# A change to a kernel

A Trainium2 kernel in raw Bass. Each change is traced through the code before it is run; then its result is given, and at the end why.

## The inputs

From the reference program:

~~~python
kernel_name = 'mk_adj_preln_d2_adj_r2_33d497'
_drawn_inputs = setup_inputs
def setup_inputs(seed: int=0):
    np.random.seed(seed)
    _w = jnp.asarray
    def _rec_inputs():
        import jax
        import jax.numpy as jnp
        _gk = jax.random.key(seed)
        x = -0.0005207 + 1.001 * jax.random.normal(jax.random.fold_in(_gk, 1), (8192, 128), jnp.float32)
        _a = jax.random.bernoulli(jax.random.fold_in(_gk, 2), 0.000244141, (8192, 8192))
        _a = jnp.logical_or(_a, jnp.swapaxes(_a, -1, -2))
        _a = jnp.logical_or(_a, jnp.eye(8192, dtype=bool))
        _af = _a.astype(jnp.float32)
        _af = _af * jax.random.uniform(jax.random.fold_in(_gk, 3), (8192, 8192), jnp.float32, 0.05, 1)
        adj = _af
        return (x, adj)
    x, adj = _rec_inputs()
    def _L0_gnn_setup():
        import jax, jax.numpy as jnp
        import numpy as np
        N = 8192
        F_IN = 128
        F_OUT = 128
        key = jax.random.key(seed)
        k1, k2, k3, k4 = jax.random.split(key, 4)
        x = jax.random.normal(k1, (N, F_IN), dtype=jnp.float32)
        adj = jax.random.uniform(k2, (N, N), dtype=jnp.float32)
        bound = 1.0 / np.sqrt(2 * F_IN)
        W = jax.random.uniform(k3, (F_OUT, 2 * F_IN), minval=-bound, maxval=bound, dtype=jnp.float32)
        b = jax.random.uniform(k4, (F_OUT,), minval=-bound, maxval=bound, dtype=jnp.float32)
        return {'x': x, 'adj': adj, 'W': W, 'b': b}
    _L0_gnn_all = _L0_gnn_setup()
    _L0_gnn_in = {k: v for k, v in _L0_gnn_all.items() if k in ('W', 'b')}
    del _L0_gnn_all
    def _L1_gnn_setup():
        import jax, jax.numpy as jnp
        import numpy as np
        N = 4096
        D = 128
        key = jax.random.key(seed)
        kx, ka, kw1, kw2 = jax.random.split(key, 4)
        x = jax.random.normal(kx, (N, D), dtype=jnp.float32)
        A = jax.random.uniform(ka, (N, N), dtype=jnp.float32)
        s = 0.05
        W1 = jax.random.normal(kw1, (D, D), dtype=jnp.float32) * s
        b1 = jnp.zeros((D,), dtype=jnp.float32)
        W2 = jax.random.normal(kw2, (D, D), dtype=jnp.float32) * s
        b2 = jnp.zeros((D,), dtype=jnp.float32)
        return {'x': x, 'A': A, 'W1': W1, 'b1': b1, 'W2': W2, 'b2': b2}
    _L1_gnn_all = _L1_gnn_setup()
    _L1_gnn_in = {k: v for k, v in _L1_gnn_all.items() if k in ('W1', 'b1', 'W2', 'b2')}
    del _L1_gnn_all
    return {'x': x, 'adj': adj, 'L0_gnn_W': _L0_gnn_in['W'], 'L0_gnn_b': _L0_gnn_in['b'], 'L1_gnn_W1': _L1_gnn_in['W1'], 'L1_gnn_b1': _L1_gnn_in['b1'], 'L1_gnn_W2': _L1_gnn_in['W2'], 'L1_gnn_b2': _L1_gnn_in['b2']}
def setup_inputs(seed=0):
    import zlib
    import numpy as np
    out = dict(_drawn_inputs(seed))
    spreads = {'L1_gnn_b1': (0.0, 0.1), 'L1_gnn_b2': (0.0, 0.1)}
    factors = {}
    for name, (base, spread) in spreads.items():
        noise = np.random.default_rng([zlib.crc32(name.encode()), seed]).standard_normal(out[name].shape)
        drawn = base * np.exp(spread * noise) if base else spread * noise
        out[name] = jnp.asarray(drawn.astype(out[name].dtype))
    for name, factor in factors.items():
        out[name] = (out[name] * factor).astype(out[name].dtype)
    return out
~~~

## The kernel

This version passes the check below. Parts that the changes do not touch are left out, as marked.

~~~python
from collections import namedtuple
from contextlib import ExitStack
import concourse.bass as bass
from concourse import mybir
F32 = mybir.dt.float32
F32R = mybir.dt.float32r
BF16 = mybir.dt.bfloat16
ALU = mybir.AluOpType
ACT = mybir.ActivationFunctionType
P = 128
N = 8192
F = 128
R = 1024
CHUNKS = N // R
BANK = 512
HALVES = R // BANK
SLABS = R // P
PER_TILE = 1
TILES = SLABS // PER_TILE
DEPTH = 4
TILES_OF_ROWS = CHUNKS * TILES
HALF = SLABS // 2
EPS = 1e-5
LEAD_ONLY, SHARED, SIDE_ONLY, EXTRA = "lead", "shared", "side", "extra"
Block = namedtuple("Block", "chunk rows j n kind g_needed extras extra_rows slab")
LEAD = (0, 1, 0)
SIDE = (1, 0)
LATE = 2
EARLY = 2 * CHUNKS + CHUNKS // 2
FETCHED = CHUNKS - 2
def plan():
    chunks = []
# ... lines 33 to 61 left out
def has_side(runs):
    return any(blk[-1] == SHARED for _, blocks in runs for blk in blocks)
ON_SIDE = CHUNKS
def places(blk, sweep):
    if blk.kind == SHARED:
        return 0, 2
    g = LEAD[sweep] if blk.kind == LEAD_ONLY else SIDE[sweep]
    return g, g + 1
def straight_blocks(c):
    return 2 * CHUNKS if c == 0 else CHUNKS if c == 2 else 2 if c < 2 * CHUNKS else 1
LATE_STATS = {5: range(0, 3), 6: range(3, 6), 7: range(6, SLABS)}
LATE_NORM = {11: range(0, 2), 12: range(2, 4), 13: range(4, 5), 14: range(5, 6), 15: range(6, SLABS)}
HALF_CHUNK = range(SLABS // 2), range(SLABS // 2, SLABS)
def ln_unit(i):
    return i + 1
def ln1_unit(c):
    return CHUNKS + 1 + c
UNITS = 2 * CHUNKS + 1
def splits_rows(blk):
    return blk.chunk <= 2 * CHUNKS and not (blk.chunk == 0 and blk.rows == 1)
def rows_split(blk):
    return blk.n // 2 if blk.chunk == 0 else blk.n + -CHUNKS
STATS_AT = {1: 0, 2: 1, 3: 2, 5: 3, 6: 4, 7: 5, 9: 6, 10: 7}
NORM_AT = {5: 0, 6: 1, 8: 2, 9: 3, 10: 4, 11: 5, 12: 6, 13: 7}
PAIR = 2 * SLABS
BY_HALVES = 3
LAST_PIECES = [slice(0, R // 2)], [slice(R // 2, R * 3 // 4), slice(R * 3 // 4, R)]
WARM_UP = 14
SECOND_STATS = {5: range(0, 2), 6: range(2, 4), 7: range(4, 6), 8: range(6, SLABS)}
SECOND_NORM = {11: range(0, 2), 12: range(2, 4), 13: range(4, 6), 14: range(6, 7), 15: range(7, SLABS)}
def g_count(sweep, j, kind):
    which = sweep + (kind != LEAD_ONLY)
    if which == 0:
        return ln_unit(j) + 1
    if which == 1:
        return ln1_unit(j) + 1
    return UNITS + CHUNKS - j
def build(nc, adj_t, x_rows, consts, out_rows):
    chunks = plan()
# ... lines 101 to 103 left out
    extras_before = [0]
# ... lines 105 to 107 left out
    final = len(chunks) - 1
    def ends_with_extra(c):
        return c != 1 and chunks[c][2][-1][1][-1][-1] == EXTRA
    lead_ends = starts[1:]
# ... lines 112 to 128 left out
    with ExitStack() as ctx:
        def sb(name, shape, dt=F32):
            return ctx.enter_context(nc.sbuf_tensor(name, shape, dt))
        def psum(name, shape):
            return ctx.enter_context(nc.psum_tensor(name, shape, F32))
        def sem(name):
            return ctx.enter_context(nc.semaphore(name))
        x1_dram = nc.dram_tensor("x1_rows", [CHUNKS, P, R], F32, kind="Internal").ap()
        lead_acc = psum("lead_acc", [P, 2, R])
        side_acc = psum("side_acc", [P, R])
        work_ps = psum("work_ps", [P, R])
        h_all = sb("h_all", [P, 2, N])
        part = sb("part", [P, N])
# ... lines 142 to 147 left out
        s_buf = sb("s_buf", [P, R])
        o_buf = sb("o_buf", [P, 2, R])
# ... lines 150 to 161 left out
        eps_set = sem("eps_set")
        identity_set = sem("identity_set")
        tile_loaded = [sem(f"tile_loaded{v}") for v in range(TILES)]
        high_ready = sem("high_ready")
        g_high_ready = sem("g_high_ready")
        g_rest_ready = sem("g_rest_ready")
        rest_ready = sem("rest_ready")
        slab_used = sem("slab_used")
        first_half_summed = sem("first_half_summed")
        half_loaded = [sem(f"half_loaded{q}") for q in range(2)]
        rows_loaded = [sem(f"rows_loaded{i}") for i in range(CHUNKS)]
        x1_stored = [sem(f"x1_stored{p}") for p in range(2)]
        x1_back = [sem(f"x1_back{i}") for i in range(FETCHED)]
        early_loaded = [sem(f"early_loaded{v}") for v in range(TILES)]
        stats_ready = sem("stats_ready")
        var_ready = sem("var_ready")
        dev_ready = sem("dev_ready")
        inv_ready = sem("inv_ready")
        shift_ready = sem("shift_ready")
# ... lines 181 to 187 left out
        sum_ready = sem("sum_ready")
        applied = sem("applied")
        applied_saved = sem("applied_saved")
        side_saved = sem("side_saved")
        extra_saved = sem("extra_saved")
        out_ready = sem("out_ready")
        out_stored = [sem(f"out_stored{p}") for p in range(2)]
        last_out_ready = sem("last_out_ready")
        last_out_stored = sem("last_out_stored")
        block = ctx.enter_context(nc.Block())
        def cols(half):
            return slice(half * BANK, (half + 1) * BANK)
        def weights(q):
            return consts_sb[:, q * F:(q + 1) * F]
        w_self, w_layer = weights(0), [weights(1), weights(2), weights(3)]
        def bias_rows(sweep):
            return weights(4 + sweep).unsqueeze(1).to_broadcast([P, SLABS, F])
        def by_slab(rows):
            return rows.rearrange("p (s f) -> p s f", f=F)
        early_tiles = [h_all[:, 1, (CHUNKS - PER_TILE * (v + 1)) * R:(CHUNKS - PER_TILE * v) * R].rearrange(
            "p (s r) -> p s r", r=R) for v in range(TILES)]
        def slab_of(blk, u):
            tile = early_tiles[u // PER_TILE] if blk.chunk == EARLY else a_ring[:, u // PER_TILE]
            return tile[:, u % PER_TILE]
        def x1_place(c):
            i = chunks[c][1]
            return h_all[:, 0, chunk_cols(i + 2)] if i < FETCHED else x_buf[:, i % 2]
        def last_block(c):
            return SLABS * (starts[c + 1] - starts[c] - 1)
        def chunk_cols(i):
            return slice(i * R, (i + 1) * R)
        def slab_cols(s):
            return slice(s * F, (s + 1) * F)
        def side_chunks(c):
            return sum(1 for k, (_, _, runs) in enumerate(chunks[:c]) if has_side(runs) and k != ON_SIDE - 1)
        def run_chunk(eng, c, one_block):
            sweep, _, runs = chunks[c]
            n, extras = starts[c], extras_before[c]
            extra_rows = None
            for count, blocks in runs:
                t = 0
                while t < count and (n - starts[c] < straight_blocks(c) or count - t == 1
                                     or blocks[0][-1] == SIDE_ONLY):
                    for rows, d_rows, j, dj, kind in blocks:
                        rows += d_rows * t
                        one_block(Block(c, rows, j + dj * t, n, kind, g_count(sweep, j, kind) + abs(dj) * t,
                                        extras, extra_rows, (n - starts[c]) * SLABS))
                        n, extras = n + 1, extras + (kind == EXTRA)
                        extra_rows = rows if kind == EXTRA else None
                    t += 1
                if t == count:
                    continue
                per_turn = sum(blk[-1] == EXTRA for blk in blocks)
                with eng.Fori(0, count - t) as k:
                    for q, (rows, d_rows, j0, dj, kind) in enumerate(blocks):
                        if d_rows:
                            rows = k + (rows + t)
                        j = j0 if dj == 0 else k + (j0 + t) if dj > 0 else k * -1 + (j0 - t)
                        needed = g_count(sweep, j0, kind)
                        one_block(Block(c, rows, j, k * len(blocks) + (n + q), kind,
                                        k + (needed + t) if dj else needed,
                                        k + extras if per_turn else extras, extra_rows, None))
                        extras += kind == EXTRA
                        extra_rows = rows if kind == EXTRA else None
                n += (count - t) * len(blocks)
                extras += (count - t - 1) * per_turn
        @block.sync
        def _(sp):
            def load_block(blk):
                if blk.chunk == EARLY:
                    return
                for v in range(TILES):
                    if blk.chunk > 0 or blk.slab > 0:
                        last = 2 if blk.chunk == EARLY + 1 else 1
                        sp.wait_ge(rest_ready, blk.n * SLABS + (PER_TILE * (v + 1) - SLABS * last))
                    if blk.chunk == 0 and blk.slab == 0 and v < 2:
                        continue
                    sp.dma_start(a_ring[:, v], adj_t[bass.ds(blk.rows * TILES_OF_ROWS + blk.j * TILES + v, 1)].rearrange(
                        "o p s r -> p (o s) r")).then_inc(tile_loaded[v], 16)
            for q in range(2):
                sp.dma_start(x_raw[:, cols(q)], x_rows[0, :, cols(q)]).then_inc(half_loaded[q], 16)
            sp.dma_start(a_ring[:, 0], adj_t[0]).then_inc(tile_loaded[0], 16)
            sp.wait_ge(half_loaded[0], 16)
            sp.dma_start(a_ring[:, 1], adj_t[1]).then_inc(tile_loaded[1], 16)
            sp.wait_ge(tile_loaded[0], 16)
            for c in range(len(chunks)):
                run_chunk(sp, c, load_block)
            pieces = [*LAST_PIECES[0], *LAST_PIECES[1]]
            for k, piece in enumerate(pieces):
                sp.wait_ge(last_out_ready, k + 1)
                sp.dma_start(out_rows[chunks[final][1], :, piece], o_buf[:, final % 2, piece]
                             ).then_inc(last_out_stored, 16)
            sp.wait_ge(last_out_stored, 16 * len(pieces))
        @block.gpsimd
        def _(pool):
            nc.gpsimd.memset(eps_col[:], EPS).then_inc(eps_set, 1)
            nc.gpsimd.memset(identity[:], 0.0).then_inc(identity_set, 1)
            pool.wait_ge(identity_set, 1)
            nc.gpsimd.affine_select(out=identity[:], in_=identity[:], compare_op=ALU.not_equal, fill=1.0,
                                    base=0, pattern=[[-1, P]], channel_multiplier=1).then_inc(identity_set, 1)
            pool.wait_ge(tile_loaded[0], 16)
            pool.dma_start(x_raw[:, chunk_cols(1)], x_rows[1]).then_inc(rows_loaded[1], 16)
            pool.wait_ge(slab_used, 1)
            pool.dma_start(consts_sb[:], consts).then_inc(consts_loaded, 16)
            for i in range(2, CHUNKS):
                pool.wait_ge(slab_used, max(PAIR * (i - 2) - 7, 4))
                pool.dma_start(x_raw[:, chunk_cols(i)], x_rows[i]).then_inc(rows_loaded[i], 16)
            for i in range(CHUNKS):
                pool.wait_ge(applied_saved, i + 1)
                pool.dma_start(x1_dram[i], x_buf[:, i % 2]).then_inc(x1_stored[i % 2], 16)
            for p in range(2):
                pool.wait_ge(x1_stored[p], 16 * (CHUNKS // 2))
            for j in reversed(range(1, CHUNKS)):
                pool.wait_ge(slab_used, SLABS * (freed[j] + 1))
                if j >= 2:
                    pool.dma_start(h_all[:, 0, chunk_cols(j)], x1_dram[j - 2]).then_inc(x1_back[j - 2], 16)
                for v in (CHUNKS - 1 - j,) if j > 1 else (CHUNKS - 2, CHUNKS - 1):
                    pool.dma_start(early_tiles[v], adj_t[chunks[EARLY][1] * TILES_OF_ROWS + v]
                                   ).then_inc(early_loaded[v], 16)
            for c in range(2 * CHUNKS, final):
                pool.wait_ge(out_ready, c - 2 * CHUNKS + 1)
                pool.dma_start(out_rows[chunks[c][1]], o_buf[:, c % 2]).then_inc(out_stored[c % 2], 16)
            for p in range(2):
                pool.wait_ge(out_stored[p], 16 * len(range(2 * CHUNKS + p, final, 2)))
        @block.scalar
        def _(act):
            def deviation(k, slabs):
                act.wait_ge(var_ready, k + 1)
                nc.scalar.activation(dev[:, k % 2, slabs.start:slabs.stop],
                                     mean_var[:, k % 2, slabs.start:slabs.stop, 1], ACT.Sqrt, bias=eps_col[:, 0:1]
                                     ).then_inc(dev_ready, 1)
            def norm_rows(k, out, rows, slabs, last):
                act.wait_ge(shift_ready, k + 1)
                for s in slabs:
                    a = nc.scalar.activation(out[:, slab_cols(s)], rows[:, slab_cols(s)], ACT.Relu,
                                             bias=shift[:, s:s + 1], scale=inv[:, s:s + 1])
                if s == last:
                    a.then_inc(h_ready, 1)
            def norm_x(k, i, slabs, last=SLABS - 1):
                norm_rows(k, h_all[:, 0, chunk_cols(i)], x_raw[:, chunk_cols(i)], slabs, last)
            def norm_x1(c, slabs):
                norm_rows(ln1_unit(c), h_all[:, 1, chunk_cols(c)], x_buf[:, c % 2], slabs, SLABS - 1)
            def save_turned(i):
                act.wait_ge(turned, i + 1)
                if i >= 2:
                    act.wait_ge(self_product, i - 1)
                nc.scalar.activation(o_buf[:, i % 2], work_ps[:], ACT.Copy).then_inc(turned_saved, 1)
            def save_self(i):
                act.wait_ge(self_product, i + 1)
                nc.scalar.activation(base[:, chunk_cols(i)], side_acc[:], ACT.Copy).then_inc(self_saved, 1)
            def save_sum(c):
                act.wait_ge(slab_used, SLABS * lead_ends[c])
                if c:
                    act.wait_ge(applied, c)
                acc = side_acc[:] if c == ON_SIDE else lead_acc[:, c % 2]
                nc.scalar.activation(s_buf[:], acc, ACT.Copy).then_inc(sum_ready, 1)
            def split_block(blk):
                a, b = places(blk, chunks[blk.chunk][0])
                for u in range(SLABS):
                    if u % PER_TILE == 0:
                        if blk.chunk == EARLY:
                            act.wait_ge(early_loaded[u // PER_TILE], 16)
                        else:
                            act.wait_ge(tile_loaded[u // PER_TILE], blk.n * 16 + (16 if blk.chunk < EARLY else 0))
                    if blk.chunk > 0 or blk.slab > 0 or u >= DEPTH:
                        act.wait_ge(slab_used, blk.n * SLABS + (u + 1 - DEPTH))
                    nc.scalar.activation(a_high[:, u % DEPTH], slab_of(blk, u), ACT.Copy).then_inc(high_ready, 1)
                    if u % HALF == 0 and splits_rows(blk):
                        if blk.chunk == 0 and blk.slab == 0:
                            if u == 0:
                                norm_x(0, 0, HALF_CHUNK[0], HALF - 1)
                            act.wait_ge(h_ready, u // HALF + 1)
                        elif u == 0:
                            act.wait_ge(h_ready, blk.g_needed)
                        nc.scalar.activation(
                            g_high[:, a:b, u:u + HALF].rearrange("p g s f -> p g (s f)"),
# ... lines 364 to 367 left out
            def save_side(c):
                sweep, i, runs = chunks[c]
                if has_side(runs) and c != ON_SIDE - 1:
                    act.wait_ge(slab_used, SLABS * (starts[c + 1] - ends_with_extra(c)))
                    if sweep == 0:
                        act.wait_ge(base_ready, c + 1)
                    else:
                        act.wait_ge(sum_ready, c + 1)
                    nc.scalar.activation(part[:, chunk_cols(i)], side_acc[:], ACT.Copy).then_inc(side_saved, 1)
            def relu(c):
                act.wait_ge(applied_saved, c + 1)
                nc.scalar.activation(h_all[:, 0, chunk_cols(chunks[c][1])], o_buf[:, c % 2], ACT.Relu
                                     ).then_inc(h_ready, 1)
            def steps_after(c, slab):
                if c == 0:
                    b, u = slab // PAIR, slab % PAIR
                    if b == 0:
                        if u == 0:
                            deviation(1, HALF_CHUNK[1])
                        if 2 <= u <= 3:
                            norm_x(1, 0, range(2 * u, 2 * u + 2))
                        if u == 10:
                            deviation(2, range(SLABS))
                        if u in SECOND_NORM:
                            norm_x(2, 1, SECOND_NORM[u])
                    elif b + 1 < CHUNKS:
                        if u == 1:
                            deviation(ln_unit(b + 1), range(SLABS))
                        if u in NORM_AT:
                            norm_x(ln_unit(b + 1), b + 1, range(NORM_AT[u], NORM_AT[u] + 1))
                    if u == 7:
                        save_turned(b)
                    if u == (14 if b < CHUNKS - 1 else 12):
                        save_self(b)
                    if slab == SLABS * lead_ends[0] + 3:
                        save_sum(0)
                elif c < CHUNKS:
                    if slab == 3:
                        save_sum(c - 1)
                    if c == 2:
                        if slab == 1:
                            deviation(ln1_unit(0), range(SLABS))
                        if 4 <= slab <= 11:
                            norm_x1(0, range(slab - 4, slab - 3))
                        if slab == 21:
                            deviation(ln1_unit(1), range(SLABS))
                        if 22 <= slab <= 23:
                            norm_x1(1, HALF_CHUNK[slab - 22])
                    else:
                        if slab == 5:
                            save_side(c - 1)
                        if slab == 13:
                            deviation(ln1_unit(c - 1), range(SLABS))
                        if 14 <= slab <= 15:
                            norm_x1(c - 1, HALF_CHUNK[slab - 14])
                    if c == CHUNKS - 1:
                        late = slab - late_slab
                        if late == 3:
                            save_sum(c)
                        if late == 9:
                            deviation(ln1_unit(c), range(SLABS))
                        if late in LATE_NORM:
                            norm_x1(c, LATE_NORM[late])
                else:
                    if c == ON_SIDE + 1 and slab == 3:
                        save_sum(ON_SIDE)
                    if slab == 5 and not ends_with_extra(c - 1):
                        save_side(c - 1)
                    if CHUNKS < c <= 2 * CHUNKS and slab == (14 if ends_with_extra(c - 1) else 6):
                        relu(c - 1)
                    if ends_with_extra(c) and slab == last_block(c) + 5:
                        save_side(c)
            act.wait_ge(eps_set, 1)
            nc.scalar.activation(table_ready[:], eps_col[:], ACT.Sqrt)
            deviation(0, HALF_CHUNK[0])
            for c in range(len(chunks)):
                run_chunk(act, c, split_block)
        @block.vector
        def _(dve):
            def slab_stats(k, rows, slabs, last=SLABS - 1):
                if slabs.start == 0 and k:
                    dve.wait_ge(var_ready, k)
                for s in slabs:
                    bn = nc.vector.bn_stats(stats[:, s], rows[:, slab_cols(s)])
                if s == last:
                    bn.then_inc(stats_ready, 1)
            def variance(k, slabs):
                dve.wait_ge(stats_ready, k + 1)
                if k >= 2:
                    dve.wait_ge(dev_ready, k - 1)
                for s in slabs:
                    bn = nc.vector.bn_aggr(mean_var[:, k % 2, s], stats[:, s])
                bn.then_inc(var_ready, 1)
            def row_shift(k, slabs):
                some = slice(slabs.start, slabs.stop)
                if k:
                    dve.wait_ge(h_ready, k)
                dve.wait_ge(dev_ready, k + 1)
                nc.vector.reciprocal(inv[:, some], dev[:, k % 2, some]).then_inc(inv_ready, 1)
                dve.wait_ge(inv_ready, k + 1)
                nc.vector.scalar_tensor_tensor(out=shift[:, some], in0=mean_var[:, k % 2, some, 0], scalar=-1.0,
                                               in1=inv[:, some], op0=ALU.mult, op1=ALU.mult
                                               ).then_inc(shift_ready, 1)
            def x1_stats(c, slabs):
                dve.wait_ge(applied_saved, c + 1)
                slab_stats(ln1_unit(c), x_buf[:, c % 2], slabs)
            def x_stats(i, slabs):
                if slabs.start == 0:
                    dve.wait_ge(rows_loaded[i], 16)
                slab_stats(ln_unit(i), x_raw[:, chunk_cols(i)], slabs)
            def base_plus_x(i):
                dve.wait_ge(self_saved, i + 1)
                nc.vector.tensor_tensor(base[:, chunk_cols(i)], base[:, chunk_cols(i)], x_raw[:, chunk_cols(i)], ALU.add
                                        ).then_inc(base_has_x, 1)
            def add_base_bias(i):
                dve.wait_ge(base_has_x, i + 1)
                if i == 0:
                    dve.wait_ge(consts_loaded, 16)
                rows = by_slab(base[:, chunk_cols(i)])
                nc.vector.tensor_tensor(rows, rows, bias_rows(0), ALU.add).then_inc(base_ready, 1)
            def first_output(c):
                dve.wait_ge(applied, c + 1)
                if c >= 2:
                    dve.wait_ge(x1_stored[c % 2], 16 * (c // 2))
                nc.vector.tensor_tensor(x_buf[:, c % 2], work_ps[:], base[:, chunk_cols(c)], ALU.add
                                        ).then_inc(applied_saved, 1)
            def split_block(blk):
                a, b = places(blk, chunks[blk.chunk][0])
                for u in range(SLABS):
                    dve.wait_ge(high_ready, blk.n * SLABS + (u + 1))
                    nc.vector.tensor_tensor(a_rest[:, u % DEPTH], slab_of(blk, u),
                                            a_high[:, u % DEPTH].bitcast(F32), ALU.subtract).then_inc(rest_ready, 1)
                    if u % HALF == 0 and splits_rows(blk):
                        dve.wait_ge(g_high_ready, rows_split(blk) * 2 + (u // HALF + 1))
                        nc.vector.tensor_tensor(
                            g_rest[:, a:b, u:u + HALF].rearrange("p g s f -> p g (s f)"),
                            h_all[:, a:b, bass.ds(blk.j * R + u * F, HALF * F)],
                            g_high[:, a:b, u:u + HALF].rearrange("p g s f -> p g (s f)").bitcast(F32),
                            ALU.subtract).then_inc(g_rest_ready, 1)
                    if blk.slab is not None:
                        steps_after(blk.chunk, blk.slab + u)
                    if u == 3 and blk.extra_rows is not None:
                        save_extra(blk.extra_rows, blk.chunk, blk.n, blk.extras)
            def finish_sum(c, some=slice(0, R)):
                sweep, i, _ = chunks[c]
                if c == final and some == cols(0):
                    dve.wait_ge(first_half_summed, 1)
                else:
                    dve.wait_ge(slab_used, SLABS * lead_ends[c])
                dve.wait_ge(applied, c)
                acc = lead_acc[:, c % 2, some]
                if sweep == 1 and i <= 1:
                    nc.vector.tensor_copy(s_buf[:, some], acc).then_inc(sum_ready, 1)
                else:
                    dve.wait_ge(side_saved, side_chunks(CHUNKS) if sweep == 1 else side_chunks(2 * CHUNKS))
                    if sweep == 2:
                        dve.wait_ge(extra_saved, extras_before[-1])
                    nc.vector.tensor_tensor(s_buf[:, some], acc, part[:, chunk_cols(i)][:, some], ALU.add
                                            ).then_inc(sum_ready, 1)
            def add_bias(c):
                dve.wait_ge(applied, c + 1)
                if c < 2 * CHUNKS + 2:
                    if c >= CHUNKS + 2:
                        dve.wait_ge(h_ready, UNITS + c - CHUNKS - 1)
                else:
                    dve.wait_ge(out_stored[c % 2], 16 * (c // 2 - CHUNKS))
                nc.vector.tensor_tensor(by_slab(o_buf[:, c % 2]), by_slab(work_ps[:]), bias_rows(chunks[c][0]), ALU.add
                                        ).then_inc(applied_saved, 1)
            def relu_plus_x1(c, some=slice(0, R), late=0):
                dve.wait_ge(applied_saved, c + 1 + late)
                if chunks[c][1] < FETCHED:
                    dve.wait_ge(x1_back[chunks[c][1]], 16)
                return nc.vector.scalar_tensor_tensor(out=o_buf[:, c % 2, some], in0=o_buf[:, c % 2, some], scalar=0.0,
                                                      in1=x1_place(c)[:, some], op0=ALU.max, op1=ALU.add)
            def save_extra(rows, c, n, number):
                dve.wait_ge(slab_used, n * SLABS)
                where = part[:, bass.ds(rows * R, R)]
                if c == CHUNKS + 1:
                    nc.vector.tensor_copy(where, work_ps[:]).then_inc(extra_saved, 1)
                else:
                    dve.wait_ge(side_saved, side_chunks(c))
                    dve.wait_ge(extra_saved, number + -1)
                    nc.vector.tensor_tensor(where, work_ps[:], where, ALU.add).then_inc(extra_saved, 1)
            def steps_after(c, slab):
                if c == 0:
# ... lines 553 to 584 left out
                elif c < CHUNKS:
# ... lines 586 to 615 left out
                    if c == CHUNKS - 1:
# ... lines 617 to 621 left out
                        if late == 7:
                            variance(ln1_unit(c), range(SLABS))
                        if late == 9:
                            row_shift(ln1_unit(c), range(SLABS))
                elif c > CHUNKS:
                    if slab == 2 and not ends_with_extra(c - 1) and c - 1 != ON_SIDE:
                        finish_sum(c - 1)
                    if ends_with_extra(c) and slab == last_block(c) + 3:
                        finish_sum(c)
                    if slab == 8 and ends_with_extra(c - 1):
                        save_extra(CHUNKS - 1, c - 1, starts[c], extras_before[c])
                    if slab == (13 if ends_with_extra(c - 1) else 5):
                        add_bias(c - 1)
                    if slab == (7 if c == final else 6) and c > 2 * CHUNKS:
                        relu_plus_x1(c - 1).then_inc(out_ready, 1)
            dve.wait_ge(half_loaded[0], 16)
            slab_stats(0, x_raw[:, chunk_cols(0)], HALF_CHUNK[0], HALF - 1)
            variance(0, HALF_CHUNK[0])
            dve.wait_ge(half_loaded[1], 16)
            slab_stats(1, x_raw[:, chunk_cols(0)], HALF_CHUNK[1])
            row_shift(0, HALF_CHUNK[0])
            variance(1, HALF_CHUNK[1])
            for c in range(len(chunks)):
                run_chunk(dve, c, split_block)
            for half in range(HALVES):
                finish_sum(final, cols(half))
            for half in range(HALVES):
                out = o_buf[:, final % 2, cols(half)]
                dve.wait_ge(applied, final + 1 + half)
                if half == 0:
                    dve.wait_ge(out_stored[final % 2], 16 * (final // 2 - CHUNKS))
                nc.vector.tensor_tensor(by_slab(out), by_slab(work_ps[:, cols(half)]),
                                        bias_rows(2)[:, 0:HALF], ALU.add).then_inc(applied_saved, 1)
                for piece in LAST_PIECES[half]:
                    relu_plus_x1(final, piece, half).then_inc(last_out_ready, 1)
        @block.tensor
        def _(pe):
            def turn(i):
                pe.wait_ge(h_ready, ln_unit(i) + 1)
                if i:
                    pe.wait_ge(turned_saved, i)
                for s in range(SLABS):
                    mm = nc.tensor.transpose(work_ps[:, s * P:(s + 1) * P],
                                             h_all[:, 0, i * R + s * F:i * R + (s + 1) * F], identity[:])
                mm.then_inc(turned, 1)
            def by_weights(out, turned_rows, w, slabs=range(SLABS)):
                for s in slabs:
                    mm = nc.tensor.matmul(out[:, slab_cols(s)], turned_rows[:, s * P:(s + 1) * P], w,
                                          start=True, stop=True)
                return mm
            def self_term(i):
                pe.wait_ge(turned_saved, i + 1)
                if i == 0:
                    pe.wait_ge(consts_loaded, 16)
                if i:
                    pe.wait_ge(self_saved, i)
                by_weights(side_acc, o_buf[:, i % 2], w_self).then_inc(self_product, 1)
            def apply_weights(c):
                pe.wait_ge(sum_ready, c + 1)
                if c:
                    pe.wait_ge(applied_saved, c)
                else:
                    pe.wait_ge(turned_saved, CHUNKS)
                if extras_before[c + 1]:
                    pe.wait_ge(extra_saved, extras_before[c + 1])
                by_weights(work_ps, s_buf, w_layer[chunks[c][0]]).then_inc(applied, 1)
            PRODUCTS = (g_high, a_high), (g_high, a_rest), (g_rest, a_high)
            def wait_for(blk, u, w, a):
                new_rows = u % HALF == 0 and splits_rows(blk)
                if (w, a) == (g_high, a_high):
                    pe.wait_ge(high_ready, blk.n * SLABS + (u + 1))
                    if new_rows:
                        pe.wait_ge(g_high_ready, rows_split(blk) * 2 + (u // HALF + 1))
                elif a is a_rest:
                    pe.wait_ge(rest_ready, blk.n * SLABS + (u + 1))
                elif new_rows:
                    pe.wait_ge(g_rest_ready, rows_split(blk) * 2 + (u // HALF + 1))
            def product_block(blk):
                c = blk.chunk
# ... lines 701 to 703 left out
                if c == ON_SIDE:
                    accs = [(LEAD[1], side_acc[:], False)]
                elif c == 0:
                    accs = [(LEAD[0], lead_acc[:, blk.rows], blk.slab == SLABS * blk.rows)]
                elif blk.kind == LEAD_ONLY:
                    accs = [(LEAD[sweep], lead_acc[:, c % 2], opens_lead)]
                elif blk.kind == SHARED:
                    accs = [(LEAD[sweep], lead_acc[:, c % 2], opens_lead), (SIDE[sweep], side_acc[:], opens_side)]
                elif blk.kind == SIDE_ONLY:
                    accs = [(SIDE[sweep], side_acc[:], False)]
                else:
                    accs = [(SIDE[sweep], work_ps[:], True)]
                if opens_lead and c >= 2:
                    pe.wait_ge(sum_ready, c - 1)
                if opens_side:
                    if side_chunks(c):
                        pe.wait_ge(side_saved, side_chunks(c))
                    else:
                        pe.wait_ge(self_saved, CHUNKS)
                if blk.kind == EXTRA:
                    pe.wait_ge(h_ready, blk.g_needed)
                    if c > CHUNKS + 1:
                        pe.wait_ge(extra_saved, blk.extras)
                for u in range(SLABS):
                    if c == final and u >= SLABS - BY_HALVES:
                        continue
                    for w, a in PRODUCTS:
                        wait_for(blk, u, w, a)
                        for g, acc, opens in accs:
                            for half in range(HALVES):
                                mm = nc.tensor.matmul(
                                    acc[:, cols(half)], w[:, g, u], a[:, u % DEPTH, cols(half)],
                                    start=opens and u == 0 and (w, a) == (g_high, a_high),
                                    stop=False, skip_group_check=True)
                    mm.then_inc(slab_used, 1)
                    if blk.slab is not None:
                        steps_after(c, blk.slab + u)
                if c == final:
                    last_slabs(blk, lead_acc[:, c % 2], LEAD[sweep])
            def last_slabs(blk, acc, g):
                for half in range(HALVES):
                    for u in range(SLABS - BY_HALVES, SLABS):
                        for w, a in PRODUCTS:
                            if half == 0:
                                wait_for(blk, u, w, a)
                            mm = nc.tensor.matmul(acc[:, cols(half)], w[:, g, u], a[:, u % DEPTH, cols(half)],
                                                  start=False, stop=False, skip_group_check=True)
                        if half == 1:
                            mm.then_inc(slab_used, 1)
                    if half == 0:
                        mm.then_inc(first_half_summed, 1)
            def steps_after(c, slab):
                if c == 0:
                    b, u = slab // PAIR, slab % PAIR
                    if u == 2:
                        turn(b)
                    if u == (10 if b < CHUNKS - 1 else 7):
                        self_term(b)
                    if slab == SLABS * lead_ends[0] + 1:
                        apply_weights(0)
                elif c < CHUNKS:
                    if slab == 2:
                        apply_weights(c - 1)
                    if c == CHUNKS - 1 and slab == late_slab + 1:
                        apply_weights(c)
                elif c > CHUNKS:
                    if slab == (10 if ends_with_extra(c - 1) else 2):
                        apply_weights(c - 1)
            pe.wait_ge(identity_set, 2)
            pe.wait_ge(var_ready, 1)
            for _ in range(WARM_UP):
                nc.tensor.matmul(work_ps[:, 0:P], identity[:], identity[:], start=True, stop=True)
            for c in range(len(chunks)):
                run_chunk(pe, c, product_block)
            for half in range(HALVES):
                pe.wait_ge(sum_ready, final + 1 + half)
                if half == 0:
                    pe.wait_ge(applied_saved, final)
                by_weights(work_ps, s_buf, w_layer[2], HALF_CHUNK[half]).then_inc(applied, 1)
def kernel(x, adj, L0_gnn_W, L0_gnn_b, L1_gnn_W1, L1_gnn_b1, L1_gnn_W2, L1_gnn_b2):
    import numpy as np
    import concourse.bacc as bacc
    from concourse.bass_utils import run_bass_kernel_spmd
    adj_t = np.asarray(adj).reshape(CHUNKS, R, TILES_OF_ROWS, PER_TILE, P).transpose(0, 2, 4, 3, 1)
    adj_t = adj_t.reshape(CHUNKS * TILES_OF_ROWS, P, PER_TILE, R)
    w0_t = np.asarray(L0_gnn_W).T
    biases = np.concatenate([np.asarray(b) for b in (L0_gnn_b, L1_gnn_b1, L1_gnn_b2)])
    arrays = {
        "adj_t": adj_t,
        "x_rows": np.asarray(x).reshape(CHUNKS, SLABS, P, F).transpose(0, 2, 1, 3).reshape(CHUNKS, P, R),
        "consts": np.concatenate([w0_t[:F], w0_t[F:], np.asarray(L1_gnn_W1), np.asarray(L1_gnn_W2),
                                  np.broadcast_to(biases, (P, 3 * F))], axis=1),
    }
    arrays = {k: np.ascontiguousarray(v) for k, v in arrays.items()}
    nc = bacc.Bacc("TRN2", target_bir_lowering=False, num_devices=1)
    ins = [nc.dram_tensor(f"in_{k}", v.shape, mybir.dt.from_np(v.dtype), kind="ExternalInput").ap()
           for k, v in arrays.items()]
    out_rows = nc.dram_tensor("out_rows", [CHUNKS, P, R], F32, kind="ExternalOutput").ap()
    build(nc, *ins, out_rows)
    r = run_bass_kernel_spmd(nc, [{f"in_{k}": v for k, v in arrays.items()}], core_ids=[0])
    out = r.results[0]["out_rows"].reshape(CHUNKS, P, SLABS, F).transpose(0, 2, 1, 3)
    return np.ascontiguousarray(out).reshape(N, F)
~~~

## The check

Each version is built for the chip and then run in the instruction-level simulator with its race detector on. The run must end, and the outputs must be finite and agree with the reference within bounds. A version can fail by a data race, a semaphore race, a deadlock, NaN or inf, wrong values, a read of memory that it has not written, or a refusal by the build. The simulator fills memory that was never written with NaN and refuses most reads of bytes that still belong to an earlier tile.

## Change 1, to the kernel above

~~~diff
--- before.py
+++ after.py
@@ -85,7 +85,7 @@
 NORM_AT = {5: 0, 6: 1, 8: 2, 9: 3, 10: 4, 11: 5, 12: 6, 13: 7}
 PAIR = 2 * SLABS
 BY_HALVES = 3
-LAST_PIECES = [slice(0, R // 2)], [slice(R // 2, R * 3 // 4), slice(R * 3 // 4, R)]
+LAST_PIECES = range(0, SLABS // 2), range(SLABS // 2, SLABS * 3 // 4), range(SLABS * 3 // 4, SLABS)
 WARM_UP = 14
 SECOND_STATS = {5: range(0, 2), 6: range(2, 4), 7: range(4, 6), 8: range(6, SLABS)}
 SECOND_NORM = {11: range(0, 2), 12: range(2, 4), 13: range(4, 6), 14: range(6, 7), 15: range(7, SLABS)}
@@ -168,6 +168,9 @@
         rest_ready = sem("rest_ready")
         slab_used = sem("slab_used")
         first_half_summed = sem("first_half_summed")
+        last_sum_seeded = sem("last_sum_seeded")
+        last_bias_seeded = sem("last_bias_seeded")
+        last_sum_saved = sem("last_sum_saved")
         half_loaded = [sem(f"half_loaded{q}") for q in range(2)]
         rows_loaded = [sem(f"rows_loaded{i}") for i in range(CHUNKS)]
         x1_stored = [sem(f"x1_stored{p}") for p in range(2)]
@@ -218,6 +221,8 @@
             return slice(i * R, (i + 1) * R)
         def slab_cols(s):
             return slice(s * F, (s + 1) * F)
+        def slabs_cols(slabs):
+            return slice(slabs.start * F, slabs.stop * F)
         def side_chunks(c):
             return sum(1 for k, (_, _, runs) in enumerate(chunks[:c]) if has_side(runs) and k != ON_SIDE - 1)
         def run_chunk(eng, c, one_block):
@@ -272,12 +277,11 @@
             sp.wait_ge(tile_loaded[0], 16)
             for c in range(len(chunks)):
                 run_chunk(sp, c, load_block)
-            pieces = [*LAST_PIECES[0], *LAST_PIECES[1]]
-            for k, piece in enumerate(pieces):
+            for k, slabs in enumerate(LAST_PIECES):
                 sp.wait_ge(last_out_ready, k + 1)
-                sp.dma_start(out_rows[chunks[final][1], :, piece], o_buf[:, final % 2, piece]
+                sp.dma_start(out_rows[chunks[final][1], :, slabs_cols(slabs)], o_buf[:, final % 2, slabs_cols(slabs)]
                              ).then_inc(last_out_stored, 16)
-            sp.wait_ge(last_out_stored, 16 * len(pieces))
+            sp.wait_ge(last_out_stored, 16 * len(LAST_PIECES))
         @block.gpsimd
         def _(pool):
             nc.gpsimd.memset(eps_col[:], EPS).then_inc(eps_set, 1)
@@ -431,17 +435,38 @@
                 else:
                     if c == ON_SIDE + 1 and slab == 3:
                         save_sum(ON_SIDE)
+                    if c == final - 1 and slab == 5:
+                        seed_last_sum()
+                    if c == final and slab == 7:
+                        seed_last_bias()
                     if slab == 5 and not ends_with_extra(c - 1):
                         save_side(c - 1)
                     if CHUNKS < c <= 2 * CHUNKS and slab == (14 if ends_with_extra(c - 1) else 6):
                         relu(c - 1)
                     if ends_with_extra(c) and slab == last_block(c) + 5:
                         save_side(c)
+            def seed_last_sum():
+                act.wait_ge(sum_ready, final - 1)
+                act.wait_ge(extra_saved, extras_before[-1])
+                act.wait_ge(side_saved, side_chunks(2 * CHUNKS))
+                nc.scalar.activation(lead_acc[:, final % 2], part[:, chunk_cols(chunks[final][1])], ACT.Copy
+                                     ).then_inc(last_sum_seeded, 1)
+            def seed_last_bias():
+                act.wait_ge(applied_saved, final)
+                nc.scalar.activation(by_slab(work_ps[:]), bias_rows(2), ACT.Copy).then_inc(last_bias_seeded, 1)
+            def save_last_sum(slabs):
+                nc.scalar.activation(s_buf[:, slabs_cols(slabs)], lead_acc[:, final % 2, slabs_cols(slabs)], ACT.Copy
+                                     ).then_inc(last_sum_saved, 1)
             act.wait_ge(eps_set, 1)
             nc.scalar.activation(table_ready[:], eps_col[:], ACT.Sqrt)
             deviation(0, HALF_CHUNK[0])
             for c in range(len(chunks)):
                 run_chunk(act, c, split_block)
+            act.wait_ge(first_half_summed, 1)
+            act.wait_ge(applied, final)
+            save_last_sum(LAST_PIECES[0])
+            act.wait_ge(slab_used, SLABS * lead_ends[final])
+            save_last_sum(LAST_PIECES[2])
         @block.vector
         def _(dve):
             def slab_stats(k, rows, slabs, last=SLABS - 1):
@@ -508,21 +533,18 @@
                         steps_after(blk.chunk, blk.slab + u)
                     if u == 3 and blk.extra_rows is not None:
                         save_extra(blk.extra_rows, blk.chunk, blk.n, blk.extras)
-            def finish_sum(c, some=slice(0, R)):
+            def finish_sum(c):
                 sweep, i, _ = chunks[c]
-                if c == final and some == cols(0):
-                    dve.wait_ge(first_half_summed, 1)
-                else:
-                    dve.wait_ge(slab_used, SLABS * lead_ends[c])
+                dve.wait_ge(slab_used, SLABS * lead_ends[c])
                 dve.wait_ge(applied, c)
-                acc = lead_acc[:, c % 2, some]
+                acc = lead_acc[:, c % 2]
                 if sweep == 1 and i <= 1:
-                    nc.vector.tensor_copy(s_buf[:, some], acc).then_inc(sum_ready, 1)
+                    nc.vector.tensor_copy(s_buf[:], acc).then_inc(sum_ready, 1)
                 else:
                     dve.wait_ge(side_saved, side_chunks(CHUNKS) if sweep == 1 else side_chunks(2 * CHUNKS))
                     if sweep == 2:
                         dve.wait_ge(extra_saved, extras_before[-1])
-                    nc.vector.tensor_tensor(s_buf[:, some], acc, part[:, chunk_cols(i)][:, some], ALU.add
+                    nc.vector.tensor_tensor(s_buf[:], acc, part[:, chunk_cols(i)], ALU.add
                                             ).then_inc(sum_ready, 1)
             def add_bias(c):
                 dve.wait_ge(applied, c + 1)
@@ -533,12 +555,12 @@
                     dve.wait_ge(out_stored[c % 2], 16 * (c // 2 - CHUNKS))
                 nc.vector.tensor_tensor(by_slab(o_buf[:, c % 2]), by_slab(work_ps[:]), bias_rows(chunks[c][0]), ALU.add
                                         ).then_inc(applied_saved, 1)
-            def relu_plus_x1(c, some=slice(0, R), late=0):
-                dve.wait_ge(applied_saved, c + 1 + late)
+            def relu_plus_x1(c):
+                dve.wait_ge(applied_saved, c + 1)
                 if chunks[c][1] < FETCHED:
                     dve.wait_ge(x1_back[chunks[c][1]], 16)
-                return nc.vector.scalar_tensor_tensor(out=o_buf[:, c % 2, some], in0=o_buf[:, c % 2, some], scalar=0.0,
-                                                      in1=x1_place(c)[:, some], op0=ALU.max, op1=ALU.add)
+                nc.vector.scalar_tensor_tensor(out=o_buf[:, c % 2], in0=o_buf[:, c % 2], scalar=0.0,
+                                               in1=x1_place(c), op0=ALU.max, op1=ALU.add).then_inc(out_ready, 1)
             def save_extra(rows, c, n, number):
                 dve.wait_ge(slab_used, n * SLABS)
                 where = part[:, bass.ds(rows * R, R)]
@@ -633,7 +655,7 @@
                     if slab == (13 if ends_with_extra(c - 1) else 5):
                         add_bias(c - 1)
                     if slab == (7 if c == final else 6) and c > 2 * CHUNKS:
-                        relu_plus_x1(c - 1).then_inc(out_ready, 1)
+                        relu_plus_x1(c - 1)
             dve.wait_ge(half_loaded[0], 16)
             slab_stats(0, x_raw[:, chunk_cols(0)], HALF_CHUNK[0], HALF - 1)
             variance(0, HALF_CHUNK[0])
@@ -643,17 +665,18 @@
             variance(1, HALF_CHUNK[1])
             for c in range(len(chunks)):
                 run_chunk(dve, c, split_block)
-            for half in range(HALVES):
-                finish_sum(final, cols(half))
-            for half in range(HALVES):
-                out = o_buf[:, final % 2, cols(half)]
-                dve.wait_ge(applied, final + 1 + half)
-                if half == 0:
-                    dve.wait_ge(out_stored[final % 2], 16 * (final // 2 - CHUNKS))
-                nc.vector.tensor_tensor(by_slab(out), by_slab(work_ps[:, cols(half)]),
-                                        bias_rows(2)[:, 0:HALF], ALU.add).then_inc(applied_saved, 1)
-                for piece in LAST_PIECES[half]:
-                    relu_plus_x1(final, piece, half).then_inc(last_out_ready, 1)
+            dve.wait_ge(slab_used, SLABS * lead_ends[final])
+            dve.wait_ge(applied, final)
+            middle = slabs_cols(LAST_PIECES[1])
+            nc.vector.tensor_copy(s_buf[:, middle], lead_acc[:, final % 2, middle]).then_inc(sum_ready, 1)
+            dve.wait_ge(out_stored[final % 2], 16 * (final // 2 - CHUNKS))
+            dve.wait_ge(x1_back[chunks[final][1]], 16)
+            for k, slabs in enumerate(LAST_PIECES):
+                some = slabs_cols(slabs)
+                dve.wait_ge(applied, final + 1 + k)
+                nc.vector.scalar_tensor_tensor(out=o_buf[:, final % 2, some], in0=work_ps[:, some], scalar=0.0,
+                                               in1=x1_place(final)[:, some], op0=ALU.max, op1=ALU.add
+                                               ).then_inc(last_out_ready, 1)
         @block.tensor
         def _(pe):
             def turn(i):
@@ -664,10 +687,10 @@
                     mm = nc.tensor.transpose(work_ps[:, s * P:(s + 1) * P],
                                              h_all[:, 0, i * R + s * F:i * R + (s + 1) * F], identity[:])
                 mm.then_inc(turned, 1)
-            def by_weights(out, turned_rows, w, slabs=range(SLABS)):
+            def by_weights(out, turned_rows, w, slabs=range(SLABS), seeded=False):
                 for s in slabs:
                     mm = nc.tensor.matmul(out[:, slab_cols(s)], turned_rows[:, s * P:(s + 1) * P], w,
-                                          start=True, stop=True)
+                                          start=s % HALF == 0 and not seeded, stop=False, skip_group_check=True)
                 return mm
             def self_term(i):
                 pe.wait_ge(turned_saved, i + 1)
@@ -713,6 +736,9 @@
                     accs = [(SIDE[sweep], side_acc[:], False)]
                 else:
                     accs = [(SIDE[sweep], work_ps[:], True)]
+                if c == final:
+                    pe.wait_ge(last_sum_seeded, 1)
+                    accs = [(LEAD[sweep], lead_acc[:, c % 2], False)]
                 if opens_lead and c >= 2:
                     pe.wait_ge(sum_ready, c - 1)
                 if opens_side:
@@ -775,11 +801,13 @@
                 nc.tensor.matmul(work_ps[:, 0:P], identity[:], identity[:], start=True, stop=True)
             for c in range(len(chunks)):
                 run_chunk(pe, c, product_block)
-            for half in range(HALVES):
-                pe.wait_ge(sum_ready, final + 1 + half)
-                if half == 0:
-                    pe.wait_ge(applied_saved, final)
-                by_weights(work_ps, s_buf, w_layer[2], HALF_CHUNK[half]).then_inc(applied, 1)
+            pe.wait_ge(last_bias_seeded, 1)
+            for k, slabs in enumerate(LAST_PIECES):
+                if k == 1:
+                    pe.wait_ge(sum_ready, final + 1)
+                else:
+                    pe.wait_ge(last_sum_saved, 1 if k == 0 else 2)
+                by_weights(work_ps, s_buf, w_layer[2], slabs, seeded=True).then_inc(applied, 1)
 def kernel(x, adj, L0_gnn_W, L0_gnn_b, L1_gnn_W1, L1_gnn_b1, L1_gnn_W2, L1_gnn_b2):
     import numpy as np
     import concourse.bacc as bacc
~~~

### Trace

1. Hunks in order.
 - `LAST_PIECES` becomes slab ranges 0..3, 4..5, 6..7, which are columns 0:512, 512:768, 768:1024.
 - Three semaphores are added: `last_sum_seeded`, `last_bias_seeded`, `last_sum_saved`.
 - `slabs_cols` is a new helper.
 - The sync tail stores three pieces, as before, through `slabs_cols`.
 - ScalarE gets `seed_last_sum` (writes `lead_acc[:, final % 2]`), `seed_last_bias` (writes `work_ps`) and two `save_last_sum` copies (`lead_acc` to `s_buf`).
 - `finish_sum` and `relu_plus_x1` lose their parts.
 - The VectorE tail becomes one middle copy from `lead_acc`, then three `scalar_tensor_tensor` reads of `work_ps`.
 - `by_weights` opens only at `s % HALF == 0`, or never when seeded.
 - The final product uses `opens` False and waits on the seed.
 - The PE tail runs three seeded pieces.

2. Are the store pieces right? `slabs_cols(range(4, 6))` gives 512:768 and `slabs_cols(range(6, 8))` gives 768:1024. The three stores cover 0:1024, and `last_out_ready` rises once per VectorE piece, to 3. The final wait is 48. These agree.

3. Does the `lead_acc` seed survive? A PE write without a start adds only where the written-bit is set, and ScalarE does not change bits; the Trainium skill's page "PSUM — Partial Sum Buffer" states both. `lead_acc` is `[P, 2, R]`, so each parity owns two banks. Chunk `final - 2` used the same parity, opened each bank once at `u == 0`, and every product wrote all 512 columns of each bank on 128 partitions. All bits there are set, so the final chunk adds to the seed.

4. Is that seed ordered? `act.wait_ge(sum_ready, final - 1)` is met by the sum of chunk `final - 2`, the last reader of that parity. `extra_saved` and `side_saved` cover `part`, the same counts that `finish_sum` waited for. PE waits `last_sum_seeded` before the final products. Meanwhile PE works on the other parity, in other banks. `finish_sum(final - 1)` also reads that other parity.

5. Could the seed deadlock? ScalarE waits at slab 5 of `final - 1`, after it has already issued slabs 0 to 5; VectorE issues the needed sum at slab 2 of that chunk. The `side_saved` count comes from ScalarE itself, from chunks below 16. The latest of these saves is issued by slab 5 of chunk 16, before this point. No cycle appears. The final chunk must be a single block, since `first_half_summed` is waited at 1; `plan` is left out, so this rests on the unchanged `last_slabs`.

6. Does the bias seed survive in `work_ps`? The last writer before it is `apply_weights(final - 1)`, at final slab 2. With the new `by_weights`, s=0 starts bank 0 and clears its bits; s=1..3 find clear bits, overwrite and set them. Then s=4 does the same for bank 1 and s=5..7 follow. After it all 1024 columns have bits set. Under the former `start=True` per slab, only the last slab of each bank would have kept its bits, so the changed flag matters and is correct. The same reasoning leaves `self_term` and the ordinary `apply_weights` giving right values.

7. Ordering of the bias seed: `act.wait_ge(applied_saved, final)`. Increments come from chunks 0 to `final - 1`, one each, so `final` means `add_bias(final - 1)` has read `work_ps`. VectorE issues it at final slab 5, which needs high copies already issued by ScalarE at slab 7. PE waits `last_bias_seeded`. `consts_sb` was awaited by VectorE long before, and the chain through `applied_saved` reaches ScalarE. The operand `bias_rows(2)` has shape `[P, 8, 128]`, matching `by_slab(work_ps[:])`, in fp32, legal for a PSUM write.

8. `save_last_sum(LAST_PIECES[0])`: it waits `first_half_summed` and `applied` at `final`, so `s_buf` is free and bank 0 of the accumulator is complete. PE then writes bank 1 only. This piece stays clear of any bank conflict.

9. Now the second half of the accumulator, columns 512:1024, one bank. ScalarE: `act.wait_ge(slab_used, SLABS * lead_ends[final])`, then a read of columns 768:1024. VectorE: `dve.wait_ge(slab_used, SLABS * lead_ends[final])`, then `tensor_copy` of columns 512:768. Does anything order the two? VectorE's other wait is `applied` at `final`, long met. ScalarE increments `last_sum_saved`, which only PE waits on; VectorE increments `sum_ready`, which ScalarE no longer waits on. Both are released by the same increment, on the same bank and on all 128 partitions. The Trainium skill, "PSUM — Partial Sum Buffer", says two engines on one bank and quadrant collide even for read against read and at disjoint columns. This is an unordered bank conflict.

10. A second place of the same kind: `work_ps` bank 1 holds slabs 4..7. PE piece 1 writes slabs 4, 5 and increments `applied` to `final + 2`. VectorE then reads `work_ps[:, 512:768]`. PE piece 2 waits only `last_sum_saved` at 2, a ScalarE count, and writes slabs 6, 7 of the same bank. Nothing makes PE wait for VectorE's read of piece 1, nor VectorE for piece 2. A TensorE write against a VectorE read in one bank follows. The previous tail split `work_ps` by whole banks, and its quarter pieces were in `o_buf`, SBUF.

11. Remaining counts. `applied` reaches `final + 1`, `+2`, `+3`, matching `final + 1 + k`. `sum_ready` reaches `final + 1` from the middle copy alone. `last_sum_saved` at 2 comes from in-order ScalarE. `s_buf` pieces are disjoint and each is written before PE reads it. `scalar_tensor_tensor` has one PSUM input and one SBUF input, legal. `out_stored` precedes the first `o_buf` write.

12. The removed guard: `x1_back[chunks[final][1]]` is indexed without `< FETCHED`. The list has 6 entries, so a final row chunk of 6 or 7 would break the build. `plan` is left out; that value is not shown, and no fault is claimed here.

13. Weighing: values come out right if accesses never overlap, since bits, seeds and counts all close. The fault met first is step 9, two engines released by one count onto one PSUM bank; step 10 follows with a PE write beside a VectorE read. Neither pair is ordered on any printed line. The forecast is a data race in the form of a PSUM bank conflict. The doubt that remains is whether the detector counts disjoint columns of one bank.

Verdict before the run: it fails with a data race (chance of passing: 17 in 100).

### Result

The version failed with a data race.

~~~text
PsumBankConflict: PSUM bank conflict (core 0): DVE READ(lead_acc) and the earlier Activation READ(lead_acc) both use PSUM bank 3, partitions 0-31, and nothing orders them: the earlier instruction is Activation instruction #1555 and engine DVE is only synchronized with Activation instructions through #1552.
Prior Instruction I-6974 : ACT Activation wait:S[slab_used]>=1112 out=[dt.float32@s_buf_set+768:[[1024, 128], [1, 256]]] in=[dt.float32@lead_acc_set+1792:[[2048, 128], [1, 256]], 0, 1, 0] func=ActivationFunctionType.Copy  update:S[last_sum_saved]++1
Current Instruction I-10440 : DVE TensorCopy wait:S[applied]>=23 out=[dt.float32@s_buf_set+512:[[1024, 128], [1, 256]]] in=[dt.float32@lead_acc_set+1536:[[2048, 128], [1, 256]]]  update:S[sum_ready]++1
~~~

## Trying a fix

Step 9 found this: ACT reads lead_acc after slab_used>=1112, VectorE's TensorCopy reads it after applied>=23, both in PSUM bank 3, unordered. ScalarE must await the middle copy's sum_ready. Step 10 needs the same on work_ps: PE's last piece must await last_out_ready at 2.

~~~diff
--- before.py
+++ after.py
@@ -467,4 +467,5 @@
             save_last_sum(LAST_PIECES[0])
             act.wait_ge(slab_used, SLABS * lead_ends[final])
+            act.wait_ge(sum_ready, final + 1)
             save_last_sum(LAST_PIECES[2])
         @block.vector
@@ -808,4 +809,6 @@
                 else:
                     pe.wait_ge(last_sum_saved, 1 if k == 0 else 2)
+                if k == 2:
+                    pe.wait_ge(last_out_ready, 2)
                 by_weights(work_ps, s_buf, w_layer[2], slabs, seeded=True).then_inc(applied, 1)
 def kernel(x, adj, L0_gnn_W, L0_gnn_b, L1_gnn_W1, L1_gnn_b1, L1_gnn_W2, L1_gnn_b2):
~~~

The middle copy lifts sum_ready to final + 1, so the two lead_acc reads take turns. VectorE's second output lifts last_out_ready to 2 without needing PE's third piece, so neither wait closes a cycle. Both later increments come in order from VectorE. The seeded sums and biases have not yet been compared with the reference; their written-bits add up, which leaves a modest risk. Chance of passing: 90 in 100.

The patched version passed the check.

The pass confirms that the two waits together leave no conflict that the check reports, and that the seeded sums and bias agree with the reference; the patched version was not run on a chip. It cures the fault. It gives up the overlap of ScalarE's last copy with VectorE's, and of PE's last piece with VectorE's second output. No run tested either hunk alone. By the printed waits, step 10's pair would still be unordered without the `last_out_ready` wait, because the middle copy that `sum_ready` counts comes before VectorE's second output.

## Why change 1 failed

The skill page "PSUM — Partial Sum Buffer" decides it: two engines may not use one bank and quadrant at once, even when both read, at disjoint columns. On trn2 it reports such reads raising `PSUM_COLLISION`, readers mostly getting wrong data. A run on a chip could meet this whenever the two copies overlap; this version was not run on one. Before the change, `finish_sum` did both final reads on VectorE alone, and `work_ps` was split by whole banks.

The trace in hindsight. The forecast was right. Step 9 decided it, and the message names that pair.

Step 13's doubt, whether disjoint columns of one bank count, is settled: they do. Step 12's doubt is settled as well, because the program was built and the patched version keeps the unguarded `x1_back` wait.

Step 10's second pair, PE writing slabs 6 and 7 of `work_ps` while VectorE reads slabs 4 and 5, was not reached by the message. The patched version orders it with `pe.wait_ge(last_out_ready, 2)`, so no run reported it.

Steps 3, 5 and 6 rested partly on left-out lines about opens, `plan` and chunk ends. The pass bears out the values that steps 3 and 6 expected, and that step 5's waits end.

To carry over. When the evacuation of a PSUM accumulator is split between ScalarE and VectorE, map each piece to its 2 KiB bank and its 32-partition quadrants. Require an order between the two engines, by a direct wait or a chain of waits, wherever pieces share both a bank and a quadrant, even if both only read and the columns are disjoint.
